# A change to a kernel

A Trainium2 kernel in raw Bass. Each change is traced through the code before it is run; then its result is given, and at the end why.

## The inputs

From the reference program:

~~~python
kernel_name = 'mk_prb_d2_jaxref_r8_3b51f5'
~~~

The reference program's inputs, by name, type and shape:

~~~text
L0_attn_x: float32 [1, 2048, 128]
L0_attn_gamma: float32 [128]
L0_attn_w_q: float32 [128, 1024]
L0_attn_w_kv: float32 [128, 2048]
L0_attn_null_kv: float32 [16, 4, 64]
L0_attn_q_scale: float32 [64]
L0_attn_k_scale: float32 [64]
L0_attn_w_out: float32 [1024, 128]
L0_ffn_ln_g: float32 [128]
L0_ffn_ln_b: float32 [128]
L0_ffn_Wr: float32 [128, 7]
L0_ffn_W1: float32 [7, 128, 512]
L0_ffn_W3: float32 [7, 128, 512]
L0_ffn_W2: float32 [7, 512, 128]
L0_ffn_W1s: float32 [128, 512]
L0_ffn_W3s: float32 [128, 512]
L0_ffn_W2s: float32 [512, 128]
L1_attn_W_q: float32 [128, 128]
L1_attn_b_q: float32 [128]
L1_attn_W_k: float32 [128, 128]
L1_attn_b_k: float32 [128]
L1_attn_W_v: float32 [128, 128]
L1_attn_b_v: float32 [128]
L1_attn_W_o: float32 [128, 128]
L1_attn_b_o: float32 [128]
L1_ffn_Wg: float32 [128, 8]
L1_ffn_W1: float32 [8, 128, 512]
L1_ffn_b1: float32 [8, 512]
L1_ffn_W2: float32 [8, 512, 128]
L1_ffn_b2: float32 [8, 128]
~~~

## The kernel

This version passes the check below. Parts that the changes do not touch are left out, as marked.

~~~python
from contextlib import ExitStack
from dataclasses import dataclass
import numpy as np
import concourse.bass as bass
from concourse import mybir
ALU = mybir.AluOpType
ACT = mybir.ActivationFunctionType
F32 = mybir.dt.float32
F16 = mybir.dt.float16
BF16 = mybir.dt.bfloat16
U32 = mybir.dt.uint32
I32 = mybir.dt.int32
AX_X = mybir.AxisListType.X
P = 128
# ... lines 15 to 17 left out
QW = 512
NQB = T // QW
TPQ = QW // P
# ... lines 21 to 43 left out
HPG1 = 4
GROUPS = H1 // HPG1
# ... lines 46 to 95 left out
def prepare(nc, mem, layer, dram, parts=None):
    routed = E - 1 if layer == 0 else E
    capacity = CAP0 if layer == 0 else CAP1
    with ExitStack() as ctx:
        def sb(name, shape, dt=F32):
            return ctx.enter_context(nc.sbuf_tensor(f"{name}_{layer}", shape, dt))
        def sem(name):
            return ctx.enter_context(nc.semaphore(f"{name}_{layer}"))
# ... lines 104 to 120 left out
        before = sb("before", [P, 2 * NT, E])
# ... lines 122 to 379 left out
        def _(pool):
# ... lines 381 to 385 left out
            if layer == 1:
                pool.memset(mem.values_all[:, :, :, :, :], 1.0).then_inc(values_set, 1)
# ... lines 388 to 393 left out
        def _(act):
# ... lines 395 to 402 left out
            act.activation(small[:, 7, :], small[:, 6, :], ACT.Exp).then_inc(exp_ready, 1)
            if layer == 1:
                act.activation(soft[:, :, :], soft[:, :, :], ACT.Exp).then_inc(exp_ready, 1)
                act.wait_ge(raw_ready, NT)
                act.wait_ge(values_set, 1)
                for a in range(HPG1):
                    v = raw[:, :, 2 * P:3 * P].rearrange("p t (g a d) -> p g t a d", a=HPG1, d=DH1)
                    act.copy(mem.values_all[:, :, :, a, 0:DH1], v[:, :, :, a, :])
                for n in range(2 * PARTS):
                    for half in range(2):
                        u = 2 * n + half
                        act.wait_ge(parts_turned, u + 1)
                        act.copy(part_t[:, n, 2 * QW * half:2 * QW * (half + 1)], ps_t[u % 3]).then_inc(parts_read, 1)
# ... lines 416 to 418 left out
        def _(pe):
# ... lines 420 to 437 left out
            if layer == 1:
# ... lines 439 to 446 left out
                for n in range(2 * PARTS):
                    pe.wait_ge(parts_ready, n + 1)
                    for half in range(2):
                        u = 2 * n + half
                        if u >= 3:
                            pe.wait_ge(parts_read, u - 2)
                        for j in range(NT // 2):
                            mm = pe.transpose(ps_t[u % 3][:, P * j:P * j + P],
                                              part[:, n // PARTS, n % PARTS, NT // 2 * half + j, :], mem.ident_h[:, :])
# ... lines 456 to 481 left out
def experts(nc, mem, layer, dram, beside=None):
    with ExitStack() as ctx:
        def sb(name, shape, dt=F32):
            return ctx.enter_context(nc.sbuf_tensor(f"f_{name}_{layer}", shape, dt))
        def sem(name):
            return ctx.enter_context(nc.semaphore(f"f_{name}_{layer}"))
        def banks(name, n):
            return [ctx.enter_context(nc.psum_tensor(f"f_{name}{k}_{layer}", [P, QW], F32)) for k in range(n)]
# ... lines 490 to 708 left out
                                    ([(result[b][0:odd, whole:whole + 1, :], ps_y[b][0:odd, P * whole:P * whole + D])] if odd else [])):
                    ins = dve.tensor_copy(here.rearrange("p c d -> p (c d)"), there)
                ins.then_inc(y_read, 1)
            def add_shared(q):
                dve.wait_ge(down_done, q + 1)
                acc = mem.acc[:, TPQ * q:TPQ * q + TPQ, :].rearrange("p t d -> p (t d)")
                dve.tensor_tensor(acc, ps_y[q % 2][:, :], acc, ALU.add).then_inc(y_read, 1)
            def step(i, blocks):
                places = places_of(i, blocks) if is_along(i) else None
                def along(count):
                    for _ in range(count if places else 0):
                        beside.vector(dve, next(places), units)
                for n in range(blocks):
                    g = i * step_blocks + n
                    for f in range(FC):
                        if f == 1 and is_block(g + 1):
                            turn_x(g + 1, (n + 1) % 2)
                        if gated:
                            gate_unit(n % 2, width, f, g * FC + (shared * FC + f + 1))
                        along(1 if f != 1 or n == 0 else 1 + TPQ)
                        if f == FC - 1 and n > 0:
                            take((n - 1) % 2, g + shared, i * (per * row_dmas) + ((n - 1) // 2 + 1) * row_dmas)
                along(TPQ)
                take((blocks - 1) % 2, g + (shared + 1), i * (per * row_dmas) + ((blocks - 1) // 2 + 1) * row_dmas)
            if beside:
                beside.clear(dve)
            dve.memset(result[0][:, 0, 0:1], 0.0).then_inc(y_read, 2)
            dve.memset(result[0][:, 0, 1:2], 0.0).then_inc(stored[0], row_dmas)
            dve.memset(result[1][:, 0, 0:1], 0.0).then_inc(stored[1], row_dmas)
            for q in range(shared):
                for f in range(FC):
                    gate_unit(q % 2, QW, f, FC * q + f + 1)
                    if f == FC - 1 and q > 0:
                        add_shared(q - 1)
            if gated:
                add_shared(NQB - 1)
            turn_x(0, 0)
            run(dve, step)
SLOTS0 = [(qb, kb) for qb in range(NQB) for kb in range(TPQ * qb + TPQ)]
NS0 = len(SLOTS0)
KT0 = NT + 1
ENDS0 = [SLOTS0.index((qb, TPQ * qb + TPQ - 1)) for qb in range(NQB)]
LATE0 = [c for c in range(NCH) if CHUNKS[c][0] >= NT - TPQ]
EARLY0 = [[c for c in range(NCH) if CHUNKS[c][0] // TPQ == qb] for qb in range(NQB - 1)]
QK_UNITS0 = NT // 2
V_UNITS0 = (KT0 + TPQ - 1) // TPQ
WINDOW = 32
WPC = QW // WINDOW
NW = NULLS + T // WINDOW
TAB_W = KT0 + NQB * NW
NPROB = 4
RING0 = 3
PAIR_LOADS0 = 4
ZEROED0 = 12
NEWTON = 3
NEWTON_STEPS = 3 + 3 * NEWTON
EARLY_AT0 = {0: (20, 23), 1: (24, 31), 2: (31, NS0 - 1)}
MAX_AT0 = [[("late", c) for c in part] for part in spread(LATE0, 0, len(LATE0) - 1, NS0)]
for qb0, (begin, end) in EARLY_AT0.items():
    for slot0, part0 in enumerate(spread(EARLY0[qb0], begin, end, NS0)):
        MAX_AT0[slot0] += [("early", c) for c in part0]
NULLS_AT0 = len(LATE0) + 4
class Ahead0:
    def __init__(self, qk):
        self.qk = {qk + u: u for u in range(QK_UNITS0)}
        self.square = {qk + 2 * g + 2: g for g in range(NQB)}
        self.sum = {qk + 2 * g + 3: g for g in range(NQB)}
        self.newton = {qk + 2 * NQB + 2 + k: (k,) for k in range(NEWTON + 1)}
        self.norm = {qk + 2 * NQB + NEWTON + 3 + g: g for g in range(NQB)}
# ... lines 778 to 784 stand in the diff
V_AT0 = {2 + u: u for u in range(V_UNITS0)}
TRANS_AT0 = {2 * g + 1: g for g in range(NQB)}
def raws0(first, last, x):
    if x >= 2 or last:
        return []
    if first and x == 0:
        return [(1, FIRST0), (2, AFTER_FIRST0)]
    return [(x + 2, NEXT0)]
NEG_AT0 = {len(LATE0) - 1: (0, NQB - 1)} | {end: (1, qb) for qb, (_, end) in EARLY_AT0.items()}
TURN_AT0 = {1: (0, 2), 17: (0, NQB - 1), 25: (1, 0), 33: (1, 1)}
DEN_AT0 = {(end + 2) % NS0: qb for qb, end in enumerate(ENDS0)}
TAKE_AT0 = {(end + 3) % NS0: qb for qb, end in enumerate(ENDS0)}
INVERT_AT0 = {(end + 4) % NS0: qb for qb, end in enumerate(ENDS0)}
SPREAD_AT0 = {(end + 5) % NS0: qb for qb, end in enumerate(ENDS0)}
SCALE_AT0 = {(end + 6) % NS0: qb for qb, end in enumerate(ENDS0)}
OUT_AT0 = {(end + 7) % NS0: qb for qb, end in enumerate(ENDS0)}
TAIL0 = 8
@dataclass
class Unit:
    kind: str
    what: tuple
    at: int
    num: int
    acts: bool
    nth: int
    free: tuple
class Ring0:
    def __init__(self, last=None):
        self.at, self.counts = 0, [0, 0]
        self.last = list(last or [None] * RING0)
    def put(self, kind, what, acts=False):
        bank = self.at % RING0
        unit = Unit(kind, what, self.at, sum(self.counts), acts, self.counts[acts], self.last[bank])
        self.last[bank] = (acts, unit.nth)
        self.at += 1
        self.counts[acts] += 1
        return unit
    def skip(self):
        self.at += 1
    def carried(self):
        assert self.at % RING0 == 0
        return [(acts, nth - self.counts[acts]) for acts, nth in self.last]
def mask_half(mem, a, h, start, stop):
    rows = slice(P // 2 * a, P // 2 * a + P // 2)
    if a != h:
        return mem.swapped[rows, 0:P], mem.swapped[rows, P + start:P + stop]
    if start < P:
        return mem.ident_b[rows, :], mem.mask_qb[rows, start:stop]
    return mem.ident_b[rows, :], mem.mask_kb[rows, start - P:stop - P]
def mask_queries(pe, mem, blocks):
    for h in range(2):
        lo, last = P // 2 * h, []
        for a in range(2):
            select, mask = mask_half(mem, a, h, lo, P)
            last.append(pe.matmul(blocks[a][:, lo:P], select, mask, start=False, stop=h == 1))
    return last
def mask_keys(pe, mem, blocks, lo, hi):
    for h in range(2):
        end = min(hi, P + P // 2) if h == 0 else hi
        for a in range(2):
            select, mask = mask_half(mem, a, h, P + lo, P + end)
            mm = pe.matmul(blocks[a][:, 0:end - lo], select, mask, start=False, stop=h == 1)
    return mm
HALF_LOADS0 = 6
def prologue0():
    ring = Ring0()
    out = [ring.put("qk", (0, u), True) for u in range(QK_UNITS0)]
    out += [ring.put("v", (0, u), True) for u in range(V_UNITS0)]
    out += [ring.put("trans", (0, k, g)) for g in range(NQB) for k in range(2)]
    out += [ring.put("nulls", (0, a)) for a in range(2)]
    for qb in range(NQB - 1):
# ... lines 856 to 932 left out
def attention0(nc, mem, dram):
    with ExitStack() as ctx:
        def sb(name, shape, dt=F32):
            return ctx.enter_context(nc.sbuf_tensor(f"a0_{name}", shape, dt))
        def sem(name):
            return ctx.enter_context(nc.semaphore(f"a0_{name}"))
# ... lines 939 to 944 left out
        newton = sb("newton", [P, 2, NT * 4])
# ... lines 946 to 953 left out
        prob = sb("prob", [P, NPROB, 2, QW])
# ... lines 955 to 968 left out
        ps_st = [ctx.enter_context(nc.psum_tensor(f"a0_st{k}", [P, 2, QW], F32)) for k in range(2)]
        ps_ot = ctx.enter_context(nc.psum_tensor("a0_ot", [P, QW], F32))
# ... lines 971 to 996 left out
        newton_step = sem("newton_step")
# ... lines 998 to 1087 left out
        def _(pe):
# ... lines 1089 to 1092 left out
            def put(unit, base, pair, i):
# ... lines 1094 to 1140 left out
                elif kind == "den":
                    x, qb = what
                    end = ENDS0[qb]
                    pe.wait_ge(added, i * (2 * NS0) + NS0 * x + end + 1 - (NS0 if qb == NQB - 1 else 0))
                    pe.wait_ge(exp_done, i * (2 * NS0) + NS0 * x + end + 1 - (NS0 if qb == NQB - 1 else 0))
                    buf, c0 = end % NPROB, first_col0(0, TPQ - 1)
                    for a in range(2):
                        pe.matmul(bank[64 * a:64 * a + 64, :], ones[:, :], prob_sum[:, qb % 2, a, :], start=True, stop=False)
                    for a in range(2):
                        pe.matmul(bank[64 * a:64 * a + 64, QW - NULLS:QW], ones[:, :], prob[:, buf, a, 0:NULLS],
                                  start=False, stop=False)
                    for a in range(2):
                        mm = pe.matmul(bank[64 * a:64 * a + 64, c0:QW], ones[:, :], prob[:, buf, a, c0:QW],
# ... lines 1154 to 1164 left out
            def scores(x, s):
                qb, kb = SLOTS0[s]
                st = ps_st[s % 2]
                r = kb - TPQ * qb
                c0 = first_col0(qb, kb)
# ... lines 1170 to 1182 left out
                mm = products(kb, c0, slice(QW * qb + c0, QW * qb + QW), r >= 0)
                if r >= 0:
                    skip = NULLS if r == 0 else 0
                    mm = masked(c0, skip, P - skip)
# ... lines 1187 to 1190 left out
            def weighted(x, s):
                qb, kb = SLOTS0[s]
                c0 = first_col0(qb, kb)
                end = kb == TPQ * qb + TPQ - 1
                if end:
                    for a in range(2):
                        pe.matmul(ps_ot[64 * a:64 * a + 64, QW - NULLS:QW], values[x][:, kb + 1, a, :],
                                  prob[:, s % NPROB, a, 0:NULLS], start=False, stop=False)
                for a in range(2):
                    mm = pe.matmul(ps_ot[64 * a:64 * a + 64, c0:QW], values[x][:, kb, a, :], prob[:, s % NPROB, a, c0:QW],
# ... lines 1201 to 1236 left out
        def _(act):
            def take_out(qb, slots, count):
# ... lines 1239 to 1241 left out
                act.activation(out_raw[qb % 2][:, :], ps_ot[:, :], ACT.Copy).then_inc(ot_read, 1)
# ... lines 1243 to 1269 left out
            def step(i, first=False, last=False):
                base = base0(i)
                for n, x, s, one, two in slots0(first, last)[0]:
# ... lines 1273 to 1276 left out
                    if x < 2:
                        qb, kb = SLOTS0[s]
                        c0, r = first_col0(qb, kb), kb - TPQ * qb
                        act.wait_ge(st_full, slots + 1)
                        if n >= NPROB or not first:
                            act.wait_ge(pv_done, slots - NPROB + 1)
                            act.wait_ge(added, slots - NPROB + 1)
                        for a in range(2):
                            at = r + TPQ * (NQB - 1)
                            e = act.activation(prob[:, s % NPROB, a, c0:QW], ps_st[s % 2][:, a, c0:QW], ACT.Exp,
                                               bias=table[x][:, a, at:at + 1])
                            if r == TPQ - 1:
                                e = act.activation(prob[:, s % NPROB, a, 0:NULLS], ps_st[s % 2][:, a, 0:NULLS], ACT.Exp,
                                                   bias=table[x][:, a, at + 1:at + 2])
                        e.then_inc(exp_done, 1)
                    for unit in one + two:
                        if unit.kind == "den":
                            take(unit, base, i * (2 * NQB) + outs_before(*unit.what))
                        elif unit.acts or unit.kind == "trans":
                            take(unit, base)
                    for pair, at in raws0(first, last, x):
                        if s in at.square:
                            g = at.square[s]
                            taken = place0("qk", (pair, 2 * g + 1), first, last).nth + 1
                            squares(2 * i + pair, g, base[2] + taken)
            act.wait_ge(zeroed, ZEROED0)
            for unit in prologue0()[0]:
                if unit.acts or unit.kind == "trans":
                    take(unit, (0, 0, 0))
                    if unit.kind == "qk" and unit.what[1] % 2 == 1:
                        squares(0, unit.what[1] // 2, unit.nth + 1)
            step(0, first=True)
            with act.Fori(1, PAIRS // 2 - 1) as i:
                step(i)
            step(PAIRS // 2 - 1, last=True)
        @block.gpsimd
        def _(pool):
            def add(i, n, x, s, first, last):
                qb, kb = SLOTS0[s]
                r, c0 = kb - TPQ * qb, first_col0(qb, kb)
                slots = i * (2 * NS0) + n
                into = prob_sum[:, qb % 2, :, :]
                here = prob[:, s % NPROB, :, :]
                if kb == 0 or r == TPQ - 1:
                    return
                pool.wait_ge(exp_done, slots + 1)
                if kb == 1:
                    if qb >= 2 or x == 1 or not first:
                        pool.wait_ge(pv_done, slots - s + ENDS0[(qb + 2) % NQB] + 1 - (NS0 if qb < 2 else 0))
                    before = prob[:, (s - 1) % NPROB, :, :]
                    if c0 > 0:
                        pool.tensor_tensor(into[:, :, 0:c0], before[:, :, 0:c0],
                                           ones[:, 0:1].unsqueeze(1).to_broadcast([P, 2, c0]), ALU.mult)
                    pool.tensor_tensor(into[:, :, c0:QW], before[:, :, c0:QW], here[:, :, c0:QW],
                                       ALU.add).then_inc(added, 2)
                else:
                    pool.wait_ge(added, slots)
                    pool.tensor_tensor(into[:, :, c0:QW], into[:, :, c0:QW], here[:, :, c0:QW],
                                       ALU.add).then_inc(added, 2 if r == TPQ - 2 else 1)
            def normalise(pair, g):
                rows = raw[:, TPQ * g:TPQ * g + TPQ, :].rearrange("p t (g d) -> p t g d", d=DH0)
                r = rnorm[:, 4 * TPQ * g:4 * TPQ * (g + 1)].rearrange("p (t g) -> p t g", g=4)
                pool.wait_ge(newton_step, pair * NEWTON_STEPS + NEWTON_STEPS)
                pool.tensor_tensor(rows, rows, r.unsqueeze(3).to_broadcast([P, TPQ, 4, DH0]), ALU.mult).then_inc(qn_done, 1)
            def scale_out(qb, count):
                pool.wait_ge(rden_loaded, 32 * count + 32)
                pool.wait_ge(ot_read, count + 1)
                pool.tensor_tensor(out_t[:, :], out_raw[qb % 2][:, :], rden[:, :], ALU.mult).then_inc(scaled, 1)
# ... lines 1345 to 1350 stand in the diff
                        scale_out(SCALE_AT0[s], i * (2 * NQB) + outs_before(x, SCALE_AT0[s]))
                    ahead = 2 if s == ENDS0[3] else 1
                    if x < 2 and x + ahead < (2 if last else 4) and not (first and x + ahead < 3):
                        for g in POOL_NORM0.get(s, ()):
                            normalise(2 * i + x + ahead, g)
            link = chain(pool, zeroed)
            link(pool.memset(ones[:, :], 1.0))
            link(pool.memset(k_shift[:, :], 0.0))
            for a in range(2):
                link(pool.memset(k_shift[64 * a:64 * a + 1, :], 1.0))
            for x in range(2):
                link(pool.memset(q_shift[x][:, :], 0.0))
                link(pool.memset(k_hi[x][:, KW:P * KT0], 0.0))
                link(pool.memset(k_lo[x][:, KW:P * KT0], 0.0))
                link(pool.memset(values[x][:, NT, :, :], 0.0))
            for c in range(CHOICES):
                pool.indirect_dma_start(back[c // NT][:, c % NT, :], None, mem.expert_out[0][:, :],
                                        bass.IndirectOffsetOnAxis(ap=mem.slot_from[0][:, c:c + 1], axis=0)).then_inc(gathered, 16)
            pool.wait_ge(gathered, 16 * CHOICES)
            for k in range(2):
                weights = mem.weights[0][:, NT * k:NT * k + NT].unsqueeze(2).to_broadcast([P, NT, D])
                pool.tensor_tensor(back[k][:, :, :], back[k][:, :, :], weights, ALU.mult).then_inc(combined, 1)
            for k in range(2):
                pool.wait_ge(combined, k + 2)
                pool.tensor_tensor(mem.acc[:, :, :], mem.acc[:, :, :], back[k][:, :, :], ALU.add).then_inc(combined, 1)
            step(0, first=True)
            with pool.Fori(1, PAIRS // 2 - 1) as i:
                step(i)
            step(PAIRS // 2 - 1, last=True)
        @block.vector
        def _(dve):
            def take(unit, base, pair, i):
                kind, what, bank = unit.kind, unit.what, bank_of(unit)
                dve.wait_ge(ring_full, base[0] + unit.num + 1)
                if kind == "nulls":
                    a = what[1]
                    dve.tensor_copy(maxima[:, :, a, :, 0:NULLS],
                                    bank[:, 0:NULLS * NT].rearrange("p (q j n) -> p q j n", q=NQB, j=TPQ)).then_inc(done_v, 1)
                elif kind == "max":
                    x, a, c = what
                    qt, n, lo, hi = CHUNKS[c]
                    at, count = NULLS + WPC * n, (hi - lo) // WINDOW
                    dve.reduce_max(maxima[:, qt // TPQ, a, qt % TPQ, at:at + count],
                                   bank[:, 0:hi - lo].rearrange("p (w k) -> p w k", k=WINDOW), AX_X).then_inc(done_v, 1)
                elif kind == "trans":
                    x, k, g = what
                    (hi, lo), at = (((q_hi, q_lo), 0), ((k_hi, k_lo), NULLS))[k]
                    cols = slice(at + QW * g, at + QW * g + QW)
                    dve.wait_ge(hi_done, pair * (2 * NQB) + 2 * g + k + 1)
                    dve.scalar_tensor_tensor(out=lo[x % 2][:, cols], in0=bank[:, :], scalar=mem.scales[:, k:k + 1],
                                             in1=hi[x % 2][:, cols], op0=ALU.mult, op1=ALU.subtract).then_inc(done_v, 1)
                elif kind == "turn":
                    qb = what[1]
                    if not (isinstance(pair, int) and pair == 0 and qb < 2):
                        dve.wait_ge(row_loaded[(qb + 2) % NQB], 32 * pair + (32 if qb >= 2 else 0))
                    dve.tensor_copy(max_row[qb % 2][:, :], bank[:, :].bitcast(F16)[0:2 * TPQ, 0:P]).then_inc(done_v, 1)
                elif kind == "out":
                    qb = what[1]
                    acc = mem.acc[:, TPQ * qb:TPQ * qb + TPQ, :].rearrange("p t d -> p (t d)")
                    dve.tensor_tensor(acc, bank[:, :], acc, ALU.add).then_inc(done_v, 1)
            def negate(x, qb, pair, done):
                dve.wait_ge(done_v, done)
                count = NULLS + WPC * (qb + 1)
                at = KT0 + NW * qb
                lift = table[x][:, :, at:at + count].unsqueeze(2).to_broadcast([P, 2, TPQ, count])
                dve.tensor_tensor(level[:, :, :, 0:count], maxima[:, qb, :, :, 0:count], lift, ALU.add).then_inc(neg_step, 1)
                dve.wait_ge(neg_step, pair * NQB + qb + 1)
                dve.reduce_max(neg_max[:, :], level[:, :, :, 0:count].rearrange("p a j n -> p (a j) n"), AX_X,
# ... lines 1419 to 1423 left out
            def inverse_roots(pair, part):
                done = 3 * part
                def link(ins):
                    nonlocal done
                    done += 1
                    ins.then_inc(newton_step, 1)
                    dve.wait_ge(newton_step, pair * NEWTON_STEPS + done)
                half, square = newton[:, 0, :], newton[:, 1, :]
                if part == 0:
# ... lines 1433 to 1437 left out
                    dve.tensor_scalar(half, ssq[:, :], -0.5, None, ALU.mult)
                    link(dve.tensor_scalar(rnorm[:, :].bitcast(I32), square.bitcast(I32), -1.0, float(0x5F3759DF), ALU.mult, ALU.add))
                else:
                    link(dve.tensor_tensor(square, rnorm[:, :], rnorm[:, :], ALU.mult))
                    link(dve.tensor_tensor(square, square, half, ALU.mult))
# ... lines 1443 to 1453 left out
            def step(i, first=False, last=False):
                base = base0(i)
                for n, x, s, one, two in slots0(first, last)[0]:
# ... lines 1457 to 1473 left out
                    for pair, at in raws0(first, last, x):
                        if s in at.sum:
                            sums(2 * i + pair, at.sum[s])
                        for part in at.newton.get(s, ()):
                            inverse_roots(2 * i + pair, part)
                        if at is not NEXT0 and s in at.norm:
# ... lines 1480 to 1501 left out
SLOTS1 = [(qb, kt) for qb in range(NQB) for kt in range(TPQ * qb + TPQ)]
NS1 = len(SLOTS1)
ENDS1 = [SLOTS1.index((qb, TPQ * qb + TPQ - 1)) for qb in range(NQB)]
LAST_QB = NQB - 1
ALL1 = GROUPS * NS1
# ... lines 1507 to 1511 left out
TURN_AT1 = {(s1 + 1) % NS1: (ahead1 if s1 + 1 < NS1 else ahead1 - 1, qb1) for s1, (ahead1, qb1) in NEG_AT1.items()}
# ... lines 1513 to 1520 left out
GROUP_LOADS = HPG1 * HEAD_LOADS1
# ... lines 1522 to 1530 left out
def slots1():
    at, out = TURNS_BEFORE1, []
    for n in range(ALL1 + TAIL1):
        g, s = divmod(n, NS1)
# ... lines 1535 to 1539 left out
        at += HPG1 if chunk else 0
# ... lines 1541 to 1545 left out
        for qb, end in enumerate(ENDS1):
            whose, j = divmod(n - end - OUT_AFTER1, NS1)
# ... lines 1548 to 1550 left out
            for kind, after in (("trans", TRANS_AFTER1), ("proj", PROJ_AFTER1)):
                if n - end - after == NS1 * (GROUPS - 1):
# ... lines 1553 to 1560 left out
def attention1(nc, mem, dram, out, parts):
    with ExitStack() as outer:
        values_all = mem.values_all
        own = first_memory1(outer, nc)
        experts(nc, mem, 1, dram, FirstMaxima(own, dram, parts))
        attend1(nc, mem, dram, out, parts, values_all, own)
def first_memory1(ctx, nc):
# ... lines 1568 to 1572 left out
    own.fold = ctx.enter_context(nc.sbuf_tensor("a1_fold", [P, HPG1 * FOLD1], F32))
    own.maxima = ctx.enter_context(nc.sbuf_tensor("a1_maxima", [P, NQB, HPG1, TPQ, NQB], F32))
# ... lines 1575 to 1585 left out
def load_operands1(sp, own, parts, x, g):
    for a in range(HPG1):
        features = slice(DH1 * (HPG1 * g + a), DH1 * (HPG1 * g + a) + DH1)
# ... lines 1589 to 1591 left out
        sp.dma_start(own.qs[x][at:at + 2 * DH1, :],
                     parts[0, 0:1, features, :].to_broadcast([2, DH1, T])).then_inc(own.loaded[x], 16)
        sp.dma_start(own.ks[x][at:at + 2 * DH1, :], parts[1, 0:2, features, :]).then_inc(own.loaded[x], 16)
        at += 2 * DH1
        sp.dma_start(own.qs[x][at:at + DH1, :], parts[0, 1, features, :]).then_inc(own.loaded[x], 16)
        sp.dma_start(own.ks[x][at:at + DH1, :], parts[1, 0, features, :]).then_inc(own.loaded[x], 16)
def rows_of(a):
    return slice(32 * a, 32 * a + ROWS1)
def quarter(mem, a, h, lo, hi):
    table, rows = mem.turned_tables[(h - a) % HPG1], slice(32 * a, 32 * a + 32)
    return table[rows, 0:P], table[rows, lo:hi]
def max_heads1(pe, mem, own, x, c, heads, banks, full, done, free):
    qt, _, lo, hi = CHUNKS[c]
    diag = hi == P * (qt + 1)
    for a, bank, before in zip(heads, banks, free):
        if before is not None:
            pe.wait_ge(done, before)
        mm = pe.matmul(bank[:, 0:hi - lo], own.qs[x][rows_of(a), P * qt:P * qt + P], own.ks[x][rows_of(a), lo:hi],
                       start=True, stop=not diag)
        if not diag:
            mm.then_inc(full, 1)
    if diag:
        for h in range(4):
            for a, bank in zip(heads, banks):
                select, mask = quarter(mem, a, h, P + 32 * h, 2 * P)
                mm = pe.matmul(bank[:, hi - lo - P + 32 * h:hi - lo], select, mask, start=False, stop=h == 3)
                if h == 3:
                    mm.then_inc(full, 1)
def max_reduce1(dve, own, a, c, bank, full, wanted, done):
    qt, n, lo, hi = CHUNKS[c]
    dve.wait_ge(full, wanted)
    dve.reduce_max(own.maxima[:, qt // TPQ, a, qt % TPQ, n:n + 1], bank[:, 0:hi - lo], AX_X).then_inc(done, 1)
class FirstMaxima:
    def __init__(self, own, dram, parts):
        self.own, self.dram, self.parts = own, dram, parts
    def gpsimd(self, pool):
        set_units1(pool, self.own, 1)
    def clear(self, dve):
        set_units1(dve, self.own, 0)
        dve.memset(self.own.zero_row[:, :].bitcast(F32), 0.0).then_inc(self.own.zeroed[0], 1)
    def sync(self, sp, x):
        if x == 0:
            sp.dma_start(self.own.fold[:, :], self.dram["fold"]).then_inc(self.own.fixed_loaded, 16)
            sp.dma_start(self.own.w_out[:, :], self.dram["w_out1"]).then_inc(self.own.fixed_loaded, 16)
        sp.wait_ge(self.own.zeroed[x], 3 - x)
        load_operands1(sp, self.own, self.parts, x, x)
    def pairs(self, unit, units):
        every = [(n, c, half) for n, c in enumerate(EARLY1) for half in range(2)]
        return every[len(every) * unit // units:len(every) * (unit + 1) // units]
    def tensor(self, pe, mem, unit, units):
        own = self.own
        if unit == 0:
            pe.wait_ge(own.loaded[0], 16 * GROUP_LOADS)
        for n, c, half in self.pairs(unit, units):
            a = 2 * half
            before = HPG1 * n + a
            max_heads1(pe, mem, own, 0, c, (a, a + 1), own.ps_mx, own.mx_full, own.mx_done,
                       (before - 1, before) if before > 0 else (None, None))
    def vector(self, dve, unit, units):
        own = self.own
        for n, c, half in self.pairs(unit, units):
            for a in (2 * half, 2 * half + 1):
                max_reduce1(dve, own, a, c, own.ps_mx[a % 2], own.mx_full, HPG1 * n + a + 1, own.mx_done)
def attend1(nc, mem, dram, out, parts, values_all, own):
    with ExitStack() as ctx:
        def sb(name, shape, dt=F32):
            return ctx.enter_context(nc.sbuf_tensor(f"a1_{name}", shape, dt))
        def sem(name):
# ... lines 1660 to 1665 stand in the diff
        normed = sb("normed", [P, TPQ, D])
        normed_t = sb("normed_t", [P, QW])
        neg_wide = sb("neg_wide", [P, HPG1 * TPQ])
        neg_max = sb("neg_max", [P, HPG1 * TPQ], F16)
        max_row = [sb(f"max_row{k}", [HPG1 * TPQ, P], F16) for k in range(2)]
        back = sb("back", [P, CHOICES, D])
# ... lines 1672 to 1677 stand in the diff
        st_full = sem("st_full")
        exp_done = sem("exp_done")
        pv_done = sem("pv_done")
        ot_read = sem("ot_read")
        neg_step = sem("neg_step")
        neg_ready = sem("neg_ready")
        ring_full = sem("ring_full")
        ring_done = sem("ring_done")
        row_loaded = [sem(f"row_loaded{qb}") for qb in range(NQB)]
        fin_step = sem("fin_step")
        norm_ready = sem("norm_ready")
        stored = sem("stored")
        block = ctx.enter_context(nc.Block())
        def bank_of(at):
            return ring[at % RING1]
# ... lines 1693 to 1698 stand in the diff
        def _(sp):
            def turn_row(g, qb, done):
                sp.wait_ge(ring_done, done)
                for a in range(HPG1):
                    sp.dma_start(qs[g % 2][32 * a:32 * a + 1, QW * qb:QW * qb + QW].rearrange("o (t p) -> o t p", p=P),
                                 max_row[qb % 2][TPQ * a:TPQ * a + TPQ, :]).then_inc(row_loaded[qb], 16)
            for qb in range(TURNS_BEFORE1):
                turn_row(0, qb, qb + 1)
            for slot in slots1():
                for kind, (g, qb), at in slot.others:
                    if kind == "turn":
                        turn_row(g, qb, at + 1)
                    if kind == "proj":
                        sp.wait_ge(ring_done, at + 1)
                        sp.dma_start(out[QW * qb:QW * qb + QW, :].rearrange("(t p) d -> p t d", p=P),
                                     mem.acc[:, TPQ * qb:TPQ * qb + TPQ, :]).then_inc(stored, 16)
                if slot.s == 0 and 1 <= slot.g < GROUPS - 1:
                    sp.wait_ge(exp_done, 2 * NS1 * slot.g)
                    load_operands1(sp, own, parts, (slot.g + 1) % 2, slot.g + 1)
# ... lines 1718 to 1723 stand in the diff
                                        bass.IndirectOffsetOnAxis(ap=mem.slot_from[1][:, c:c + 1], axis=0)).then_inc(gathered, 16)
            pool.wait_ge(gathered, 16 * CHOICES)
            weights = mem.weights[1][:, :].unsqueeze(2).to_broadcast([P, CHOICES, D])
            pool.tensor_tensor(back[:, :, :], back[:, :, :], weights, ALU.mult).then_inc(combined, 1)
            for k in range(2):
                pool.wait_ge(combined, k + 1)
                pool.tensor_tensor(mem.acc[:, :, :], mem.acc[:, :, :], back[:, NT * k:NT * k + NT, :],
                                   ALU.add).then_inc(combined, 1)
        @block.tensor
        def _(pe):
            turned_at = {}
            def wait_bank(at):
                if at >= RING1:
                    pe.wait_ge(ring_done, at - RING1 + 1)
            def turn(g, qb, at):
                pe.wait_ge(neg_ready, nth_block(g, qb) + 1)
                wait_bank(at)
                pe.transpose(bank_of(at)[:, :].bitcast(F16)[0:HPG1 * TPQ, 0:P], neg_max[:, :],
                             mem.ident_h[:, :]).then_inc(ring_full, 1)
            def maxima_of(chunk, half):
                g, c, at = chunk
                places = range(at + 2 * half, at + 2 * half + 2)
                max_heads1(pe, mem, own, g % 2, c, MAX_ORDER1[2 * half:2 * half + 2], [bank_of(p) for p in places],
                           ring_full, ring_done, [p - RING1 + 1 if p >= RING1 else None for p in places])
            def scores(g, s, half):
                (qb, kt), c0 = SLOTS1[s], first_col(s)
                diag = kt >= TPQ * qb
                two = (2 * half, 2 * half + 1)
                for a in two:
                    mm = pe.matmul(ps_st[half][:, a % 2, :], ks[g % 2][rows_of(a), P * kt:P * kt + P],
                                   qs[g % 2][rows_of(a), QW * qb:QW * qb + QW], start=True, stop=not diag)
                for h in range(4 if diag else 0):
                    for a in two:
                        wide = 32 * h + 32
                        select, mask = quarter(mem, a, h, 3 * P, 3 * P + wide)
                        mm = pe.matmul(ps_st[half][:, a % 2, c0:c0 + wide], select, mask, start=False, stop=h == 3)
# ... lines 1760 to 1771 stand in the diff
                bank = bank_of(at)
                if kind == "turn":
                    turn(g, qb, at)
                    return
                wait_bank(at)
                if kind == "out":
                    block, j = divmod(qb, TPQ)
                    pe.wait_ge(ot_read, nth_block(g, block) + 1)
                    mm = pe.matmul(bank[:, 0:HPG1 * FOLD1], sums[:, block % 2, P * j:P * j + P], own.fold[:, :],
                                   start=True, stop=True)
                elif kind == "trans":
                    pe.wait_ge(norm_ready, qb + 1)
                    turned_at[qb] = at
                    for j in range(TPQ):
                        mm = pe.transpose(bank[:, P * j:P * j + P], normed[:, j, :], mem.ident[:, :])
                elif kind == "proj":
                    pe.wait_ge(ring_done, turned_at[qb] + 1)
                    for j in range(TPQ):
                        mm = pe.matmul(bank[:, P * j:P * j + P], normed_t[:, P * j:P * j + P], own.w_out[:, :],
                                       start=True, stop=True)
                mm.then_inc(ring_full, 1)
            pe.wait_ge(own.fixed_loaded, 32)
            for qb in range(TURNS_BEFORE1):
                turn(0, qb, qb)
            for slot in slots1():
                n, g, s = slot.n, slot.g, slot.s
                if slot.chunk:
                    buffer, c, _ = slot.chunk
                    if buffer != g and c == EARLY1[0]:
                        pe.wait_ge(loaded[buffer % 2], 16 * GROUP_LOADS * (buffer // 2 + 1))
                    maxima_of(slot.chunk, 0)
                if n < ALL1:
                    if s == 0:
                        pe.wait_ge(loaded[g % 2], 16 * GROUP_LOADS * (g // 2 + 1))
                    if SLOTS1[s][1] == 0:
                        pe.wait_ge(row_loaded[SLOTS1[s][0]], 16 * HPG1 * (g + 1))
                    for half in range(2):
                        if n >= 1:
                            pe.wait_ge(exp_done, 2 * n - 1 + half)
                        scores(g, s, half)
                if slot.chunk:
                    maxima_of(slot.chunk, 1)
                for kind, (whose, qb), at in slot.others:
                    unit(kind, whose, qb, at)
                if 1 <= n <= ALL1:
                    weighted(n - 1)
        @block.scalar
        def _(act):
# ... lines 1820 to 1832 stand in the diff
            take_out(ALL1, LAST_QB)
        @block.vector
        def _(dve):
            def negate(g, qb, done_sem, all_done):
                dve.wait_ge(done_sem, all_done)
                view = maxima[:, qb, :, :, 0:qb + 1].rearrange("p a j c -> p (a j) c")
                dve.reduce_max(neg_wide[:, :], view, AX_X, negate=True).then_inc(neg_step, 1)
                dve.wait_ge(neg_step, nth_block(g, qb) + 1)
                dve.tensor_scalar(neg_max[:, :], neg_wide[:, :], 1.0 / SHIFT_UNIT1, None, ALU.mult).then_inc(neg_ready, 1)
            def turn(g, qb, at):
                dve.wait_ge(ring_full, at + 1)
                two_ago = nth_block(g, qb) - 2
                if two_ago >= 0:
                    dve.wait_ge(row_loaded[two_ago % NQB], 16 * HPG1 * (two_ago // NQB + 1))
                dve.tensor_copy(max_row[qb % 2][:, :], bank_of(at)[:, :].bitcast(F16)[0:HPG1 * TPQ, 0:P]).then_inc(ring_done, 1)
            def normalise(qb, taken):
                dve.wait_ge(ring_done, taken)
                tiles = slice(TPQ * qb, TPQ * qb + TPQ)
                view = heads[:, tiles, :].rearrange("p t (h f) -> p t h f", f=FOLD1)
                dve.reciprocal(rden[:, :, :], view[:, :, :, DH1]).then_inc(fin_step, 1)
                dve.wait_ge(fin_step, qb + 1)
                dve.tensor_tensor(normed[:, :, :].rearrange("p t (h f) -> p t h f", f=DH1), view[:, :, :, 0:DH1],
                                  rden[:, :, :].unsqueeze(3).to_broadcast([P, TPQ, H1, DH1]), ALU.mult).then_inc(norm_ready, 1)
            def unit(kind, g, qb, at):
                if kind == "turn":
                    turn(g, qb, at)
                    return
                bank = bank_of(at)
                dve.wait_ge(ring_full, at + 1)
                if kind == "out":
                    wide = HPG1 * FOLD1
                    dve.tensor_copy(heads[:, qb, wide * g:wide * g + wide], bank[:, 0:wide]).then_inc(ring_done, 1)
                    if g == GROUPS - 1 and qb % TPQ == TPQ - 1:
                        normalise(qb // TPQ, at + 1)
                elif kind == "trans":
                    dve.tensor_copy(normed_t[:, :], bank[:, :]).then_inc(ring_done, 1)
                elif kind == "proj":
                    acc = mem.acc[:, TPQ * qb:TPQ * qb + TPQ, :].rearrange("p t d -> p (t d)")
                    if qb == 0:
                        dve.wait_ge(combined, 3)
                    dve.tensor_tensor(acc, acc, bank[:, :], ALU.add).then_inc(ring_done, 1)
            for qb in range(TURNS_BEFORE1):
                negate(0, qb, own.mx_done, HPG1 * len(EARLY1))
                turn(0, qb, qb)
            for slot in slots1():
                if slot.chunk:
                    _, c, at = slot.chunk
                    for p, a in enumerate(MAX_ORDER1):
                        max_reduce1(dve, own, a, c, bank_of(at + p), ring_full, at + p + 1, ring_done)
                    if slot.s in NEG_AT1:
                        ahead, qb = NEG_AT1[slot.s]
                        negate(slot.g + ahead, qb, ring_done, at + HPG1)
                for kind, (whose, qb), at in slot.others:
                    unit(kind, whose, qb, at)
def build(nc, dram, out, phases="0af1AFs"):
    mem = Memory()
    with ExitStack() as ctx:
        def sb(name, shape, dt=F32):
            return ctx.enter_context(nc.sbuf_tensor(name, shape, dt))
        mem.acc = sb("acc", [P, NT, D])
        mem.y = sb("y", [P, NT, D])
        mem.hT = sb("hT", [P, T])
        mem.yaT = sb("yaT", [P, KW])
        mem.vecs = sb("vecs", [P, 3])
        mem.slot_to = [sb(f"slot_to{n}", [P, CHOICES], U32) for n in range(2)]
        mem.slot_from = [sb(f"slot_from{n}", [P, CHOICES], U32) for n in range(2)]
        mem.weights = [sb(f"weights{n}", [P, CHOICES]) for n in range(2)]
        mem.expert_in = [nc.dram_tensor(f"expert_in{n}", (SLOTS[n] + 2 * T, D), F32).ap() for n in range(2)]
        mem.expert_out = [nc.dram_tensor(f"expert_out{n}", (SLOTS[n], D), F32).ap() for n in range(2)]
# ... lines 1902 to 1931 left out
        mem.values_all = sb("values_all", [P, GROUPS, NT, HPG1, 32])
# ... lines 1933 to 1940 left out
def constants():
# ... lines 1942 to 1966 left out
    fold = np.zeros((P, HPG1 * FOLD1), f)
    for a in range(HPG1):
# ... lines 1969 to 2017 left out
~~~

## The check

Each version is built for the chip and then run in the instruction-level simulator with its race detector on. The run must end, and the outputs must be finite and agree with the reference within bounds. A version can fail by a data race, a semaphore race, a deadlock, NaN or inf, wrong values, a read of memory that it has not written, or a refusal by the build. The simulator fills memory that was never written with NaN and refuses most reads of bytes that still belong to an earlier tile.

## Change 1, to the kernel above

~~~diff
--- before.py
+++ after.py
@@ -778,7 +778,7 @@
 FIRST0 = Ahead0(0)
 AFTER_FIRST0 = Ahead0(19)
 NEXT0 = Ahead0(9)
-NEXT0.newton = {ENDS0[2]: (0, 1), ENDS0[2] + 1: (2, 3)}
+NEXT0.newton = {ENDS0[2]: (0,), ENDS0[2] + 1: (1, 2, 3)}
 POOL_NORM0 = {ENDS0[3]: (0, 1), ENDS0[0]: (2, 3)}
 FIRST_V_AT0 = {QK_UNITS0 + u: u for u in range(V_UNITS0)}
 FIRST_TRANS_AT0 = {15 + g: g for g in range(NQB)}
@@ -1345,6 +1345,8 @@
             def step(i, first=False, last=False):
                 for n in range(2 * NS0 + (TAIL0 if last else 0)):
                     x, s = divmod(n, NS0)
+                    if s == ENDS0[2] + 2 and x + 2 < (2 if last else 4) and not (first and x == 0):
+                        pool.wait_ge(newton_step, (2 * i + x + 2) * NEWTON_STEPS + NEWTON_STEPS)
                     if x < 2:
                         add(i, n, x, s, first, last)
                     if s in SCALE_AT0 and is_born(x, SCALE_AT0[s], first):
@@ -1660,6 +1662,7 @@
             return ctx.enter_context(nc.semaphore(f"a1_{name}"))
         qs, ks, maxima = own.qs, own.ks, own.maxima
         prob = sb("prob", [P, 2, HPG1, QW])
+        prob_diag = sb("prob_diag", [P, TPQ - 1, HPG1, QW])
         sums = sb("sums", [P, 2, QW])
         heads = sb("heads", [P, NT, H1 * FOLD1])
         rden = sb("rden", [P, TPQ, H1])
@@ -1672,6 +1675,7 @@
         ps_st = [ctx.enter_context(nc.psum_tensor(f"a1_st{k}", [P, 2, QW], F32)) for k in range(2)]
         ps_ot = ctx.enter_context(nc.psum_tensor("a1_ot", [P, QW], F32))
         ring = own.ps_mx + [ctx.enter_context(nc.psum_tensor("a1_mx2", [P, QW], F32))]
+        left_zero = sem("left_zero")
         gathered = sem("gathered")
         combined = sem("combined")
         loaded = own.loaded
@@ -1693,6 +1697,10 @@
         def first_col(s):
             qb, kt = SLOTS1[s]
             return max(P * (kt - TPQ * qb), 0)
+        def prob_of(n):
+            qb, kt = SLOTS1[n % NS1]
+            r = kt - TPQ * qb
+            return prob_diag[:, r - 1, :, :] if r > 0 else prob[:, n % 2, :, :]
         def nth_block(g, qb):
             return NQB * g + qb
         @block.sync
@@ -1718,6 +1726,7 @@
             sp.wait_ge(stored, 16 * NQB)
         @block.gpsimd
         def _(pool):
+            pool.memset(prob_diag[:, :, :, :], 0.0).then_inc(left_zero, 1)
             for c in range(CHOICES):
                 pool.wait_ge(exp_done, 2 * (GATHER_FROM1 + GATHER_EVERY1 * c))
                 pool.indirect_dma_start(back[:, c, :], None, mem.expert_out[1][:, :],
@@ -1760,12 +1769,12 @@
                 mm.then_inc(st_full, 1)
             def weighted(m):
                 g, s = divmod(m, NS1)
-                (qb, kt), c0 = SLOTS1[s], first_col(s)
+                qb, kt = SLOTS1[s]
                 pe.wait_ge(exp_done, 2 * m + 2)
                 if kt == 0 and m > 0:
                     pe.wait_ge(ot_read, nth_block(g, qb))
                 for a in range(HPG1):
-                    mm = pe.matmul(ps_ot[32 * a:32 * a + 32, c0:QW], values_all[:, g, kt, a, :], prob[:, m % 2, a, c0:QW],
+                    mm = pe.matmul(ps_ot[32 * a:32 * a + 32, :], values_all[:, g, kt, a, :], prob_of(m)[:, a, :],
                                    start=kt == 0, stop=kt == TPQ * qb + TPQ - 1)
                 mm.then_inc(pv_done, 1)
             def unit(kind, g, qb, at):
@@ -1820,13 +1829,14 @@
             def take_out(n, qb):
                 act.wait_ge(pv_done, n)
                 act.activation(sums[:, qb % 2, :], ps_ot[:, :], ACT.Copy).then_inc(ot_read, 1)
+            act.wait_ge(left_zero, 1)
             for n in range(ALL1):
                 (qb, kt), c0 = SLOTS1[n % NS1], first_col(n % NS1)
                 for half in range(2):
                     act.wait_ge(st_full, 2 * n + half + 1)
                     if half == 0 and n >= 2:
                         act.wait_ge(pv_done, n - 1)
-                    act.activation(prob[:, n % 2, 2 * half:2 * half + 2, c0:QW], ps_st[half][:, :, c0:QW], ACT.Exp,
+                    act.activation(prob_of(n)[:, 2 * half:2 * half + 2, c0:QW], ps_st[half][:, :, c0:QW], ACT.Exp,
                                    scale=SCALE1).then_inc(exp_done, 1)
                 if kt == 0 and n > 0:
                     take_out(n, (qb - 1) % NQB)
~~~

### Trace

1. The diff, in order.
- `NEXT0.newton`: vector-engine Newton parts of `inverse_roots` move between slots `ENDS0[2]` and `ENDS0[2] + 1`. Touches `newton`, `rnorm`, `newton_step`.
- `step` on gpsimd in `attention0`: a new wait on `newton_step` at `s == ENDS0[2] + 2`.
- `attend1`: new SBUF tensor `prob_diag` [128, 3, 4, 512] F32.
- New semaphore `left_zero`.
- `prob_of(n)`: chooses `prob_diag[:, r - 1]` or `prob[:, n % 2]`.
- gpsimd: memset of `prob_diag`, incrementing `left_zero`.
- `weighted`: matmuls into `ps_ot` now span all 512 columns and read `prob_of(m)`.
- scalar: a wait on `left_zero`, and Exp writes `prob_of(n)`.

2. Newton placement. The uses `NQB - 1`, `ENDS0[3]`, and `EARLY_AT0` up to qb 2 give NQB = 4 and TPQ = 4. `SLOTS0` has 4+8+12+16 = 40 entries and `ENDS0` = [3, 11, 23, 39]. Formerly slot 23 ran parts 0 and 1, and slot 24 ran 2 and 3. Now slot 23 runs `(0,)`, a proper tuple, and slot 24 runs 1, 2, 3. Each part has base `done = 3 * part`, so the waits within a pair p reach 12p+3 at slot 23, then 12p+6, +9, +12 at slot 24. NEWTON_STEPS = 3 + 3*3 = 12. The order of all links is the same. Part 0's unlinked `tensor_scalar(half, ...)` is followed by a link on a later vector instruction, and the first reader of `half` (part 1) comes after that wait. The split only separates part 0 from part 1; nothing in part 1 loses a wait.

3. Does a later reader see `rnorm` half finished? The printed reader is `normalise`, which has `pool.wait_ge(newton_step, pair * NEWTON_STEPS + NEWTON_STEPS)`. It needs all 12. Could the later writes meet an older reader? The first write of `rnorm` is still in part 0 at slot 23, and parts 1 to 3 follow it on the same queue, so whatever ordered part 0 behind pair p-1's reads orders them too. The vector-side norm uses `at is not NEXT0`, so it is not involved.

4. The new gpsimd wait: does its target match a pair whose Newton is really run then? It fires at s = 25 with `x + 2 < (2 if last else 4) and not (first and x == 0)`. `raws0` gives [] for last, the FIRST0 and AFTER_FIRST0 pair for first with x = 0, and `(x + 2, NEXT0)` otherwise.
- step 0, x = 0: no wait. x = 1: pair 3, wait 48; vector runs pair 3 at x = 1, slots 23 and 24.
- middle step i = 1, x = 0: pair 4, wait 60; x = 1: pair 5, wait 72. Both are produced at slots 23 and 24 of the same x.
- last step: 2 < 2 is false for x = 0, and the tail with x = 2 has s up to 7. No wait.
Only the vector link increments `newton_step`, and the count is monotone, so the wait names one increment.

5. Can that wait close a cycle? Gpsimd stands before `add` of slot 25 until vector finishes slot 24. Vector at slot 24 may depend on PE and scalar around slot 24. Scalar at local slot n needs `added` >= n - 3 (`slots - NPROB + 1`, relative to the step). Gpsimd's `added` after slot 22 (qb 2, r = 2, increment 2) is already 24, and slots 23 and 24 return early. So scalar may run n = 27 (needs 24) before the blocked slot 25 is needed; n = 28 needs 25. The PE `den` for qb 2 at slot 25 needs `added` = end + 1 = 24, also present. `scale_out` at 17 is past, and the next is at 29. The sums for NEXT0 stand at slots 12, 14, 16, 18. Thus vector slot 24 has no printed need of gpsimd slot 25, with three slots of slack. Part of vector's `step` is left out, but its take order follows the same slots. No cycle follows.

6. Space: `prob_diag` takes 3*4*512*4 = 24576 bytes per partition. Printed large tensors in this phase: acc 8 KiB, y 8, hT 8, yaT about 8, `values_all` 32 (if GROUPS is 4), back 16, prob 16, diag 24, sums 4, normed and normed_t 4, heads about 9. That is near 137 KiB; qs and ks add 16 to 32 KiB, and tables come on top. The Trainium skill puts usable SBUF near 208 KiB. The full total cannot be formed, since lines 1568 to 1585 and 1902 to 1940 are left out, but the visible sum leaves tens of KiB.

7. `prob_of` by hand. n = 0: qb 0, r = 0, `prob[0]`. n = 1, 2, 3: r = 1, 2, 3, `prob_diag[0..2]`. n = 4..8: r = -4..0, `prob[n % 2]`. n = 9, 10, 11: diag 0..2. n = 39: r = 3, diag 2. n = 40: r = 0, `prob[0]`. Index r - 1 is at most 2, inside TPQ - 1 = 3. An integer index drops a dimension as in `prob_sum[:, qb % 2, :, :]`, so `[:, a, :]` is [128, 512] and the Exp output is [128, 2, 512-c0], equal to the `ps_st` view.

8. Does PE now read unwritten bytes? For r <= 0, c0 = 0 and both halves of Exp fill all 512 columns. For r = 2, Exp writes 256:512, and 0:256 comes from the memset. Later Exps into the same slot have the same r and hence the same c0, so 0:c0 keeps zero throughout. Memset to Exp is ordered by `act.wait_ge(left_zero, 1)`. Memset to PE goes through that wait, then `exp_done` >= 2m+2, incremented by the Exps themselves. The memset has no wait before it, so `left_zero` reaches 1. One increment and one value, no ambiguity. A gpsimd memset to SBUF is legal; no PSUM operand is involved.

9. Reuse. Scalar at n waits `pv_done` >= n - 1, so matmuls through m = n - 2 are finished. `prob[n % 2]` is last used at n - 2 or earlier. `prob_diag[0]` is used at 1, 9, 21, 37, 41: the smallest gap is 4, and n = 41 waits for 40, covering m = 37 to 39. `prob_diag[2]`: 39 to 43, wait 42. All closed.

10. `ps_ot`. Is start still right with wider outputs? kt = 0 always has c0 = 0, even at qb 0, so the starting matmul already covered 0:512 and the bits exist in each 32-partition quadrant. The Trainium skill's PSUM page says a non-starting matmul adds where the bit is set; it adds 0 * value in 0:c0. `values_all` was memset to 1.0 and then filled, so it is finite. 512 fp32 columns is exactly one bank. `take_out` waits `pv_done` >= n, and the next start waits `ot_read`, both untouched. Removing `c0` from `weighted` leaves no remaining use of it there.

11. Weighing: neither the Newton move nor the gpsimd wait produces a mismatch. The riskiest new access is PE's read of columns 0:c0 of `prob_diag`; `act.wait_ge(left_zero, 1)` with `pe.wait_ge(exp_done, 2 * m + 2)` closes it. What remains is the SBUF total, not fully printed, and hidden vector lines around slot 24. The forecast is that the version passes.

Verdict before the run: it passes the check (chance of passing: 90 in 100).

### Result

The version passed the check. It also gave the right result on a Trainium2 chip.

## Why change 1 passed

A near version deadlocked:

~~~text
DeadlockException: Deadlock detected!
simulate(): machine quiescent with 47 timeline(s) still parked — deadlock:
  core 0 I-10911: parked on SemWait { wait: SyncWait { sync_type: semaphore, id: 164, ant_name: Some("a0_newton_step"), wait_mode: sem_ge_imm, wait_value: Some(36), wait_reg: None }, receive_overhead_ns: 8 }
  core 0 I-12155: parked on SemWait { wait: SyncWait { sync_type: semaphore, id: 146, ant_name: Some("a0_ring_full"), wait_mode: sem_ge_imm, wait_value: Some(165), wait_reg: None }, receive_overhead_ns: 7 }
[cut]
~~~

From that version to this one:

~~~diff
--- before.py
+++ after.py
@@ -1346,5 +1346,5 @@
                 for n in range(2 * NS0 + (TAIL0 if last else 0)):
                     x, s = divmod(n, NS0)
-                    if s == ENDS0[2] + 2 and x + 2 < (2 if last else 4):
+                    if s == ENDS0[2] + 2 and x + 2 < (2 if last else 4) and not (first and x == 0):
                         pool.wait_ge(newton_step, (2 * i + x + 2) * NEWTON_STEPS + NEWTON_STEPS)
                     if x < 2:
~~~

The change adds a Pool wait at `s == ENDS0[2] + 2`, slot 25, for the whole Newton count of pair `2 * i + x + 2`. That is safe only if the Vector engine can finish the pair while Pool stands there. `NEXT0.newton` allows it, at slots 23 and 24. In the first step with `x == 0`, however, `raws0` returns `(2, AFTER_FIRST0)`. `AFTER_FIRST0 = Ahead0(19)` puts Newton at `qk + 2 * NQB + 2 + k`, slots 29 to 32. The clause `and not (first and x == 0)` keeps Pool from waiting there.

The near version lacks only that clause. Its message shows an instruction parked on `a0_newton_step` at 36, which is (0 + 0 + 2) * 12 + 12, pair 2. Pool then stops before `add` of slot 25. `added` stays at 24, while the scalar engine at slot 28 needs 25. Likely the scores and ring units after that dry up, the `a0_ring_full` wait at 165 being a symptom, so the Vector engine never finishes slots 30 to 32. The cycle comes from the code, and the message fits it. The deciding rule is also the code's: an in-order engine must not wait for a count whose producer needs, directly or through other engines, what this engine itself feeds only after the wait.

The trace in hindsight. Step 4 decided it: it lists the first step's `x == 0` as "no wait" and matches 48, 60 and 72 to pairs finished at slots 23 and 24. Step 5 supplies the slack, `added` at 24 through scalar slot 27. Step 4 stops short of placing `AFTER_FIRST0` at slots 29 to 32, so it does not say why the exclusion is needed, and step 11 names the `prob_diag` read as the riskiest access instead. Step 5 rested partly on left-out Vector lines, step 3 on whatever already ordered part 0, and step 6 on a total that cannot be formed. The pass settles the space doubt and, in the simulator, slot 24's order. The correct chip run is separate evidence.

To carry over. When a wait is added in a software-pipelined loop, compute for each first, middle and last trip the slot where the awaited count is completed. Compare it with how far the producer can run while the waiting engine is stopped, prologue schedules such as `AFTER_FIRST0` included.
